# Two-layer vision transformer with windowed attention and expert feed-forward layers

A Trainium2 kernel in raw Bass, and a series of changes to it. Each change is traced through the code, then its result is given.

The kernel embeds 16 images as 592 token rows, kept as five row tiles in `h`, and runs two layers of attention and expert feed-forward over them. TensorE multiplies operands split into high and low float32r parts into the PSUM tensor `ps`. The Vector engine does the norms, the rotation through `turn1` and `turn2`, the softmax centering and division, and the residual adds; ScalarE does the activations, and Pool splits weights, raises variances to a power and adds biases to `h`. SBUF tensors sit at chosen offsets, and the engines are ordered only by the counting semaphores written in the code, including waits of an engine on its own earlier instructions. The second feed-forward layer takes two expert pairs at a time, the first two in straight code and the others in a `Fori` loop on each engine, and the Vector engine then adds the expert sum in `ps` to `h`.

## The inputs

The reference program's inputs, by name, type and shape:

~~~text
x: float32 [16, 3, 96, 96]
cls_tok: float32 [1, 1, 192]
L0_tok_W_proj: float32 [192, 768]
L0_tok_b_proj: float32 [192]
L0_attn_w_qkv: float32 [576, 192]
L0_attn_b_qkv: float32 [576]
L0_attn_w_proj: float32 [192, 192]
L0_attn_b_proj: float32 [192]
L0_ffn_gate_w: float32 [192, 4]
L0_ffn_gate_b: float32 [4]
L0_ffn_gate_center: float32 [4]
L0_ffn_w1: float32 [4, 192, 768]
L0_ffn_b1: float32 [4, 768]
L0_ffn_w2: float32 [4, 768, 192]
L0_ffn_b2: float32 [4, 192]
L1_attn_w_qkv: float32 [192, 576]
L1_attn_w_proj: float32 [192, 192]
L1_attn_b_proj: float32 [192]
L1_ffn_scale: float32 [192]
L1_ffn_gate_w: float32 [16, 192]
L1_ffn_gate_b: float32 [16]
L1_ffn_w1: float32 [16, 192, 384]
L1_ffn_b1: float32 [16, 384]
L1_ffn_w2: float32 [16, 192, 192]
L1_ffn_b2: float32 [16, 192]
~~~

## The kernel

This version passes the check below. Parts that the changes do not touch are left out, as marked.

~~~python
from contextlib import ExitStack
import concourse.bass as bass
from concourse import mybir
F32 = mybir.dt.float32
F32R = mybir.dt.float32r
ALU = mybir.AluOpType
ACT = mybir.ActivationFunctionType
AX_X = mybir.AxisListType.X
P = 128
IMAGES = 16
PATCH = 16
SIDE = 6
CHANNELS = 3
EMBED = 192
REST = EMBED - P
SEQ = SIDE * SIDE + 1
TOKENS = IMAGES * SEQ
HALF = TOKENS // 2
HALF_IMAGES = IMAGES // 2
TILES = (TOKENS + P - 1) // P
LAST = TOKENS - (TILES - 1) * P
PATCH_CHUNKS = CHANNELS * PATCH * PATCH // P
HEADS = 12
HEAD = EMBED // HEADS
HEADS_A = P // HEAD
HEADS_B = HEADS - HEADS_A
TRIO = 3
TRIOS = HEADS // TRIO
VCOLS = TRIO * HEAD + TRIO
STACK = TRIO * SEQ
SCALE = float(HEAD) ** -0.5
# ... lines 32 to 35 left out
TOP = 4
PAIRS = EXPERTS1 // 2
UNITS = 3
LIMIT = 7.0
EPS = 1e-5
WINDOW = 6
FAR = -1e30
EMPTY = -3e38
TAKEN = 3e38
GROUPS = [[0, 1, 2], [3, 4, 5], [6, 7], [8, 9, 10], [11, 12, 13], [14, 15]]
EARLY = dict(ident=P, cos=HALF, sin=HALF, head=HEADS_A, trio=TRIO * HEAD, bqk=6, bv=2, bproj=EMBED)
LATE = dict(b1=EXPERTS0 * CHUNKS0, pair_b1=PAIRS * 2 * UNITS, gate_b=EXPERTS0, center=EXPERTS0,
            gate1_b=EXPERTS1, bproj1=EMBED, scale=EMBED, b2=EXPERTS0 * EMBED)
MULT = dict(gate=2 * EXPERTS0, gate1=2 * EXPERTS1, b2=EMBED, far=HEADS * SEQ, same=STACK, pad=1)
MULT_SPLIT = 2 * EXPERTS0 + 2 * EXPERTS1 + EMBED
def places(widths):
    at, out = 0, {}
    for name, width in widths.items():
        out[name] = (at, at + width)
        at += width
    return out, at
EARLY_AT, EARLY_N = places(EARLY)
LATE_AT, LATE_N = places(LATE)
MULT_AT, MULT_N = places(MULT)
# ... lines 60 to 69 left out
def vit_tower(nc, x, w_embed, start, early, late, mult, att0, att1, ffn0, ffn1, out):
    ctx = ExitStack()
    with ctx:
# ... lines 73 to 75 left out
        def here(name, shape, dtype, at):
            size = 4
            for s in shape[1:]:
                size *= s
            peak[0] = max(peak[0], at + size)
            return nc.alloc_sbuf_tensor_at(name, shape, dtype, offset=at), at + -(-size // 32) * 32
        def keep(name, shape, dtype=F32):
            t, top[0] = here(name, shape, dtype, top[0])
            return t
        def region(size):
            at = top[0]
            top[0] += -(-size // 32) * 32
            return at
        def placed(at, *tensors):
            out_ = []
            for name, shape, dtype in tensors:
                t, at = here(name, shape, dtype, at)
                out_.append(t)
            return out_
        def sem(name):
            return ctx.enter_context(nc.semaphore(name))
        h = keep("h", [P, TILES, EMBED])
        n = keep("n", [P, TILES, EMBED])
        x_hi = keep("x_hi", [P, TOKENS], F32R)
        x_lo = keep("x_lo", [P, TOKENS], F32R)
        x_rest = keep("x_rest", [P, TOKENS], F32R)
        ce = keep("ce", [P, EARLY_N])
        cl = keep("cl", [P, LATE_N])
        cm_hi = keep("cm_hi", [P, MULT_N], F32R)
        cm_lo = keep("cm_lo", [P, MULT_SPLIT], F32R)
        cm_raw = keep("cm_raw", [P, MULT_N])
        stats = keep("stats", [P, TILES, 6])
        moments = keep("moments", [P, TILES, 2])
        spread = keep("spread", [P, TILES])
        square = keep("square", [P, TILES])
        rstd = keep("rstd", [P, TILES])
        minus_half = keep("minus_half", [P, TILES])
        one = keep("one", [P, 1])
        top8 = keep("top8", [P, TILES, 8])
        s0 = keep("s0", [P, TILES, 12])
        s0_left = keep("s0_left", [P, TILES, 12])
        pick0 = keep("pick0", [P, TILES, 8])
        chosen = keep("chosen", [P, TILES, EXPERTS0])
        s1 = keep("s1", [P, TILES, EXPERTS1 + TOP])
        s1_left = keep("s1_left", [P, TILES, EXPERTS1 + TOP])
        pick1 = keep("pick1", [P, TILES, 8])
        gate = keep("gate", [P, TILES, EXPERTS1])
# ... lines 123 to 130 left out
        qz_a = keep("qz_a", [P, IMAGES, STACK])
        qz_b = keep("qz_b", [REST, IMAGES, STACK])
        vb = keep("vb", [STACK, IMAGES, TRIOS, VCOLS])
        r_work = top[0]
        w_raw, px_raw = placed(r_raw, ("w_raw", [P, PATCH_CHUNKS, EMBED], F32),
                               ("px_raw", [P, PATCH_CHUNKS, TOKENS], F32))
        w_split, px_hi, px_lo = placed(r_split, ("w_split", [P, 2, PATCH_CHUNKS, EMBED], F32R),
                                       ("px_hi", [P, PATCH_CHUNKS, TOKENS], F32R),
                                       ("px_lo", [P, PATCH_CHUNKS, TOKENS], F32R))
        (start_rows,) = placed(r_work, ("start_rows", [P, TILES, EMBED], F32))
        (a0_raw,) = placed(r_att_raw, ("a0_raw", [P, ATT0_N], F32))
        (a1_raw,) = placed(r_att_raw, ("a1_raw", [P, ATT1_N], F32))
        (y,) = placed(r_att_raw, ("y", [P, TILES, EMBED], F32))
        (a0,) = placed(r_att_w, ("a0", [P, 2, ATT0_N], F32R))
        (a1,) = placed(r_att_w, ("a1", [P, 2, ATT1_N], F32R))
        (f0_raw,) = placed(r_raw, ("f0_raw", [P, 2, FFN0_N], F32))
        (f1_raw,) = placed(r_raw, ("f1_raw", [P, 2, FFN1_N], F32))
        (f0,) = placed(r_split, ("f0", [P, 2, 2, FFN0_N], F32R))
        up1, down1 = placed(r_split, ("up1", [P, 2, 2, UP1_N], F32R), ("down1", [P, 2, 2, DOWN1_N], F32R))
        kb_at = r_work + IMAGES * EMBED * 4 + 2 * TOKENS * 4
        turn1, turn2 = placed(r_work, ("turn1", [P, TOKENS], F32), ("turn2", [P, TOKENS], F32))
        o_sb, k_a, k_b, kb_a, kb_b, probs, probs_t, o_div, o_max = placed(
            r_work, ("o_sb", [SEQ, IMAGES, EMBED], F32), ("k_a", [P, TOKENS], F32), ("k_b", [REST, TOKENS], F32),
            ("kb_a", [P, IMAGES, HEADS_A, SEQ], F32), ("kb_b", [REST, IMAGES, HEADS_B, SEQ], F32),
            ("probs", [STACK, 2, HEADS, SEQ], F32), ("probs_t", [STACK, 2, TRIOS, STACK], F32),
# ... lines 156 to 167 left out
        ps = ctx.enter_context(nc.psum_tensor("ps", [P, 8, 512], F32))
        def cut(tensor, at, name):
            return tensor[:, at[name][0]:at[name][1]]
        ident = cut(ce, EARLY_AT, "ident")
        def rows_of(t):
            return P if t < TILES - 1 else LAST
        def halves(ap):
            return ap.rearrange("p (a c) -> p a c", a=2)
        def token_out(t):
            return ps[0:rows_of(t), t // 2, (t % 2) * EMBED:(t % 2 + 1) * EMBED]
        full_out = ps[:, 0:2, 0:2 * EMBED]
        last_out = ps[0:LAST, 2, 0:EMBED]
        def full_tiles(tensor):
            return tensor[:, 0:4, :].rearrange("p (a b) c -> p a (b c)", a=2)
        def features(lo, size):
            s = slice(lo, lo + size)
            return [(x_hi[:, s], 0, 0), (x_hi[:, s], 0, 1), (x_rest[:, s], 1, 0),
                    (x_rest[:, s], 1, 1), (x_lo[:, s], 0, 0)]
        def thrice(ap):
            return ap.rearrange("p (b k) -> p b k", k=SEQ).unsqueeze(2).broadcast_to([P, IMAGES, TRIO, SEQ])
        wraw_in, early_in, late_in, mult_in, att0_in, att1_in = (
            sem(s) for s in ("wraw_in", "early_in", "late_in", "mult_in", "att0_in", "att1_in"))
        px_in = [sem(f"px_in{c}") for c in range(PATCH_CHUNKS)]
        f0_in = [sem(f"f0_in{i}") for i in range(2)]
        f1_in = [sem(f"f1_in{i}") for i in range(2)]
        start_in, out_done = sem("start_in"), sem("out_done")
        px_hi_ready, px_lo_ready, embed_done = sem("px_hi_ready"), sem("px_lo_ready"), sem("embed_done")
        blank_ready, h_blank = sem("blank_ready"), sem("h_blank")
        mult_hi_ready, mult_lo_ready = sem("mult_hi_ready"), sem("mult_lo_ready")
        att_hi_ready, att_lo_ready, att1_hi_ready = sem("att_hi_ready"), sem("att_lo_ready"), sem("att1_hi_ready")
        ones_ready = sem("ones_ready")
        h_ready, h_biased = sem("h_ready"), sem("h_biased")
        stats_ready, moments_ready, spread_ready, rstd_ready, n_ready = (
            sem(s) for s in ("stats_ready", "moments_ready", "spread_ready", "rstd_ready", "n_ready"))
        y_ready, square_ready = sem("y_ready"), sem("square_ready")
        turned, x_hi_ready, x_lo_ready = sem("turned"), sem("x_hi_ready"), sem("x_lo_ready")
        A = []
        for layer in range(2):
            A.append({s: sem(f"{s}{layer}") for s in (
                "qk_done", "qk_read", "x3_act", "x3_pool", "x3_dve", "k_ready", "q_ready", "keys_act", "keys_dve", "keys_pool",
                "v_done", "v_ready", "s_done", "max_ready", "s_read", "p_ready", "pt_done", "pt_ready",
                "o_done", "div_ready", "o_ready", "ot_done", "ot_hi", "ot_lo", "proj_done")})
        gate0_done, s0_raw, s0_ready, top0_ready, pick0_ready, left0_ready, chosen_ready = (
            sem(s) for s in ("gate0_done", "s0_raw", "s0_ready", "top0_ready", "pick0_ready", "left0_ready", "chosen_ready"))
        f0_hi_ready, f0_lo_ready, up0_done, hid0_ready, hid0_hi_ready, hid0_lo_ready, down0_done, y0_added, b2_added = (
            sem(s) for s in ("f0_hi_ready", "f0_lo_ready", "up0_done", "hid0_ready", "hid0_hi_ready",
                             "hid0_lo_ready", "down0_done", "y0_added", "b2_added"))
# ... lines 215 to 225 left out
        def _(sp):
# ... lines 227 to 231 left out
            sp.dma_start(a0_raw[:], att0).then_inc(att0_in, 16)
            sp.dma_start(cm_raw[:], mult).then_inc(mult_in, 16)
            sp.dma_start(cl[:], late).then_inc(late_in, 16)
            for e in range(EXPERTS0):
                if e == 0:
# ... lines 237 to 257 left out
        def _(pool):
            def power(stage):
                pool.wait_ge(spread_ready, stage + 1)
                pool.tensor_tensor(rstd[:], spread[:], minus_half[:], ALU.pow).then_inc(rstd_ready, 1)
            def bias_rows(stage, bias, count):
                pool.wait_ge(n_ready, TILES * (stage + 1))
                pool.tensor_tensor(h[:], h[:], bias.unsqueeze(1).broadcast_to([P, TILES, EMBED]),
                                   ALU.add).then_inc(h_biased, 1)
            def three_rest(layer):
                pool.wait_ge(x_lo_ready, 8 * layer + 4)
                pool.tensor_copy(x3_rest[:].rearrange("p b (r k) -> p b r k", r=TRIO), thrice(x_rest[:])
                                 ).then_inc(A[layer]["x3_pool"], 1)
            def keys_rest(layer):
                s = A[layer]
                pool.wait_ge(s["k_ready"], 2)
                pool.wait_ge(s["v_done"], HALF_IMAGES)
                for b in range(0, IMAGES, HALF_IMAGES):
                    kk = k_b[:, b * SEQ:(b + HALF_IMAGES) * SEQ].rearrange("p (b k) -> p b k", k=SEQ)
                    pool.tensor_tensor(
# ... lines 277 to 279 left out
                        .broadcast_to([REST, HALF_IMAGES, HEADS_B, SEQ]),
                        ALU.mult).then_inc(s["keys_pool"], 1)
            def split(raw, hi, lo, hi_sem, hi_count, lo_sem):
                pool.tensor_tensor(hi, raw, one[:, 0:1].broadcast_to(list(raw.shape)), ALU.mult).then_inc(hi_sem, 1)
                pool.wait_ge(hi_sem, hi_count)
                pool.tensor_tensor(lo, raw, hi.bitcast(F32), ALU.subtract).then_inc(lo_sem, 1)
# ... lines 286 to 324 left out
            def split_pair(q, i):
                first = isinstance(i, int)
                pool.wait_ge(f1_in[q], 16 if first else i * 16 + 16)
                if not first:
                    pool.wait_ge(lin_done, i * (2 * UNITS) + UNITS * (q - 1))
                split(f1_raw[:, q, 0:UP1_N], up1[:, q, 0, :], up1[:, q, 1, :], up1_hi,
                      q + 1 if first else i * 2 + (q + 1), up1_lo)
                if not first:
                    pool.wait_ge(down1_done, i * (2 * UNITS) + UNITS * (q - 1))
                split(f1_raw[:, q, UP1_N:], down1[:, q, 0, :], down1[:, q, 1, :], down1_hi,
                      q + 1 if first else i * 2 + (q + 1), down1_lo)
            split_pair(0, 0)
            split_pair(1, 0)
            power(3)
            power(4)
            pool.wait_ge(y_ready, TILES)
            pool.tensor_tensor(h[:], h[:], y[:], ALU.add).then_inc(h_biased, 1)
            with pool.Fori(1, PAIRS // 2) as i:
                split_pair(0, i)
                split_pair(1, i)
        @block.tensor
        def _(pe):
            def mm(o, lhs, rhs, start, stop):
                return pe.matmul(o, lhs, rhs, start=start, stop=stop, skip_group_check=True)
            def turn_rows(stage):
                if stage == 0:
                    pe.wait_ge(early_in, 16)
                for lo, hi, bank in ((0, 3, 3), (3, TILES, 4)):
                    pe.wait_ge(n_ready, TILES * stage + hi)
                    for t in range(lo, hi):
                        m, at = rows_of(t), (t - lo) * P
# ... lines 356 to 361 left out
            def rows_product(w, chunk_at, signal, count):
                for t in range(TILES):
                    passes = features(t * P, rows_of(t))
                    for k, (stat, c, part) in enumerate(passes):
                        at = chunk_at[c]
                        last = mm(token_out(t), stat, w[:, part, at:at + EMBED], k == 0, k == len(passes) - 1)
                    if t >= TILES - 2:
                        last.then_inc(signal, 1)
            def attention(layer, w, chunk, units):
                s = A[layer]
                stage = 2 * layer
                pe.wait_ge(att_lo_ready, layer + 1)
                pe.wait_ge(x_lo_ready, 4 * (stage + 1))
                def queries_keys(u):
                    if u >= 2:
                        pe.wait_ge(s["k_ready"] if layer else s["qk_read"], u - 1)
                    for hf in range(2):
                        for k, (mov, c, part) in enumerate(features(hf * HALF, HALF)):
                            at = c * chunk + u * P
                            last = mm(ps[:, 3 + 2 * (u % 2) + hf, 0:HALF], w[:, part, at:at + P], mov, k == 0, k == 4)
                    last.then_inc(s["qk_done"], 1)
# ... lines 383 to 401 left out
                def scores(g):
# ... lines 403 to 405 left out
                    if g == 0:
                        pe.wait_ge(s["q_ready"], 8)
                        pe.wait_ge(s["keys_act"], KEYS_ACT[layer])
                        if KEYS_ACT[layer] < HEADS_A:
# ... lines 410 to 473 left out
            def down(hi, lo, w_hi, w_lo, first, stop):
                for k, (stat, w) in enumerate(((hi, w_hi), (hi, w_lo), (lo, w_hi))):
                    for t in range(TILES):
                        last = mm(token_out(t), stat[:, t * P:t * P + rows_of(t)], w,
                                  first and k == 0 and t % 2 == 0, stop and k == 2)
                return last
# ... lines 480 to 498 left out
            def down0(u):
                e, c = divmod(u, CHUNKS0)
                pe.wait_ge(hid0_lo_ready, u + 1)
                if c == 0 and e:
                    pe.wait_ge(y0_added, TILES * e)
                at = 2 * HIDDEN0 + c * EMBED
                down(hid0_hi[:, u % 4, :], hid0_lo[:, u % 4, :], f0[:, e % 2, 0, at:at + EMBED],
                     f0[:, e % 2, 1, at:at + EMBED], c == 0, c == CHUNKS0 - 1).then_inc(down0_done, 1)
# ... lines 507 to 534 left out
            def up1_unit(q, col, bank, signal):
                for hf in range(2):
                    for k, (mov, ch, part) in enumerate(features(hf * HALF, HALF)):
                        at = ch * 2 * UNITS * P + col * P
                        last = mm(ps[:, bank + hf, 0:HALF], up1[:, q, part, at:at + P], mov, k == 0, k == 4)
                last.then_inc(signal, 1)
            def down1_unit(slot, count, stop):
                pe.wait_ge(hid1_lo_ready, count)
                q, u = divmod(slot, UNITS)
                at = u * EMBED
                down(hid1_hi[:, slot, :], hid1_lo[:, slot, :], down1[:, q, 0, at:at + EMBED],
                     down1[:, q, 1, at:at + EMBED], False, stop).then_inc(down1_done, 1)
            def two_pairs(i):
                first = isinstance(i, int)
                for slot in range(2 * UNITS):
                    q, u = divmod(slot, UNITS)
                    if u == 0:
                        pe.wait_ge(up1_lo, q + 1 if first else i * 2 + (q + 1))
                    unit = slot if first else i * (2 * UNITS) + slot
                    broadcast_gate(q, u, 0, None if first and slot == 0 else unit * 2)
                    if not (first and slot == 0):
                        pe.wait_ge(glu_ready, unit)
                    up1_unit(q, u, 3, glu_done)
                    broadcast_gate(q, u, 1, unit * 2 + 1)
                    if not (first and slot == 0):
                        pe.wait_ge(lin_ready, unit)
                    up1_unit(q, UNITS + u, 5, lin_done)
                    if not (first and slot < UNITS):
                        if u == 0:
                            pe.wait_ge(down1_lo, q if first else i * 2 + q)
                        down1_unit((slot + UNITS) % (2 * UNITS), slot - UNITS + 1 if first else i * (2 * UNITS) + (slot - UNITS + 1), False)
# ... lines 566 to 572 left out
        def _(act):
            def copy(o, i):
                return act.activation(o, i, ACT.Copy)
            def feature_hi(stage):
                for k, (bank, lo, hi) in enumerate(TURNED):
                    act.wait_ge(turned, 4 * stage + k + 1)
                    m, dst = (REST, x_rest) if k % 2 else (P, x_hi)
                    copy(dst[0:m, lo:hi], ps[0:m, bank, 0:hi - lo]).then_inc(x_hi_ready, 1)
# ... lines 581 to 589 left out
                def soften(g):
                    m = SEQ * len(GROUPS[g])
                    act.wait_ge(s["s_read"], g + 1)
                    act.activation(probs[0:m, g % 2], probs[0:m, g % 2], ACT.Exp, scale=SCALE).then_inc(s["p_ready"], 1)
# ... lines 594 to 629 left out
            feature_hi(1)
            act.wait_ge(late_in, 16)
            for u in range(EXPERTS0 * CHUNKS0):
                act.wait_ge(up0_done, u + 1)
                if u >= 2:
                    act.wait_ge(hid0_lo_ready, u - 1)
                act.activation(halves(hid0[:, u % 2, :]), ps[:, 3 + 2 * (u % 2):5 + 2 * (u % 2), 0:HALF], ACT.Gelu,
                               bias=cl[:, LATE_AT["b1"][0] + u:LATE_AT["b1"][0] + u + 1]).then_inc(hid0_ready, 1)
            feature_hi(2)
            attention(1)
# ... lines 640 to 646 left out
            def two_pairs(i):
                first = isinstance(i, int)
                for slot in range(2 * UNITS):
                    unit = slot if first else i * (2 * UNITS) + slot
                    def keep_gate(hf):
                        act.wait_ge(bc_done, unit * 2 + (hf + 1))
                        if not (first and slot < 2) and hf == 0:
                            act.wait_ge(hid1_ready, unit - 1)
                        copy(gate_bc[:, slot % 2, hf * HALF:(hf + 1) * HALF], ps[:, 7, 0:HALF]).then_inc(bc_ready, 1)
                    keep_gate(0)
                    act.wait_ge(glu_ready, unit + 1)
                    act.activation(act1[:, slot % 2, :], glu[:, slot % 2, :], ACT.Gelu_apprx_sigmoid).then_inc(act1_ready, 1)
                    keep_gate(1)
                    act.wait_ge(hid1_ready, unit + 1)
                    if not first:
                        act.wait_ge(down1_done, unit - (2 * UNITS - 1))
                    copy(hid1_hi[:, slot, :], hid1[:, slot % 2, :]).then_inc(hid1_hi_ready, 1)
# ... lines 664 to 667 left out
        def _(dve):
            sub, add, mult = ALU.subtract, ALU.add, ALU.mult
            def tt(o, a, b, op):
                return dve.tensor_tensor(o, a, b, op)
            def norm(stage):
                dve.wait_ge(h_ready, 2 * (stage + 1))
                for t in range(TILES):
                    dve.bn_stats(stats[:, t, :], h[:, t, :]).then_inc(stats_ready, 1)
                for t in range(TILES):
                    dve.wait_ge(stats_ready, TILES * stage + t + 1)
                    dve.bn_aggr(moments[:, t, :], stats[:, t, :]).then_inc(moments_ready, 1)
                dve.wait_ge(moments_ready, TILES * (stage + 1))
                var = moments[:, :, 1]
                dve.tensor_scalar(spread[:], var, EPS, None, add).then_inc(spread_ready, 1)
                dve.wait_ge(rstd_ready, stage + 1)
                for t in range(TILES):
                    row = dve.tensor_scalar((y if stage == 3 else n)[:, t, :], h[:, t, :], moments[:, t, 0:1], rstd[:, t:t + 1], sub, mult)
                    row.then_inc(y_ready if stage == 3 else n_ready, 1)
                if stage < 3:
                    return
                tt(square[:], var, rstd[:], mult).then_inc(square_ready, 1)
                dve.wait_ge(square_ready, 1)
                tt(square[:], square[:], rstd[:], mult).then_inc(square_ready, 1)
                dve.wait_ge(square_ready, 2)
                dve.tensor_scalar(spread[:], square[:], EPS, None, add).then_inc(spread_ready, 1)
                dve.wait_ge(rstd_ready, 5)
                dve.wait_ge(late_in, 16)
                for t in range(TILES):
                    dve.wait_ge(y_ready, t + 1)
                    dve.scalar_tensor_tensor(out=n[:, t, :], in0=y[:, t, :], scalar=rstd[:, t:t + 1],
                                             in1=cut(cl, LATE_AT, "scale"), op0=mult, op1=mult).then_inc(n_ready, 1)
            def feature_lo(stage):
                for k, (bank, lo, hi) in enumerate(TURNED):
                    dve.wait_ge(x_hi_ready, 4 * stage + k + 1)
                    m = REST if k % 2 else P
                    hi_part = (x_rest if k % 2 else x_hi)[0:m, lo:hi]
                    dst = x_rest[REST:P, lo:hi] if k % 2 else x_lo[:, lo:hi]
                    tt(dst, ps[0:m, bank, 0:hi - lo], hi_part.bitcast(F32), sub).then_inc(x_lo_ready, 1)
            def place_queries(s, qz, rows, hf, make):
                b0 = hf * HALF_IMAGES
                for lo, cnt in ((0, 6), (6, 2)):
                    b = b0 + lo
                    if cnt == 6:
# ... lines 711 to 713 left out
                    else:
                        dst = diagonal(qz, b, 1, 2)
                    make(dst, b, cnt).then_inc(s["q_ready"], 1)
            def diagonal(qz, b, groups, each):
                whole = qz[:, b:b + groups * each, :]
                steps = [list(p) for p in whole.ap]
                return bass.AP(whole.tensor, whole.offset,
                               [steps[0], [each * STACK, groups], [STACK + SEQ, each], [1, SEQ]])
            def place(ap, b, groups, each):
                return ap[:, b * SEQ:(b + groups * each) * SEQ].rearrange("p (g j k) -> p g j k", g=groups, k=SEQ)
            def attention(layer):
# ... lines 725 to 727 left out
                def keys_left():
                    n_act = KEYS_ACT[layer]
                    if n_act < HEADS_A:
                        dve.wait_ge(s["k_ready"], 1)
                        left = HEADS_A - n_act
                        for b in range(0, IMAGES, HALF_IMAGES):
# ... lines 734 to 737 left out
                               ).then_inc(s["keys_dve"], 1)
                def keep_values():
                    trio = cut(ce, EARLY_AT, "trio")[0:STACK]
                    for i in range(HALF_IMAGES):
                        dve.wait_ge(s["v_done"], i + 1)
                        tt(vb[:, 2 * i:2 * i + 2, :, 0:TRIO * HEAD].rearrange("p b g c -> p (b g) c"),
                           ps[0:STACK, 7 * (1 - i % 2), 0:2 * EMBED].rearrange("p (g c) -> p g c", c=TRIO * HEAD),
                           trio.unsqueeze(1).broadcast_to([STACK, 2 * TRIOS, TRIO * HEAD]), mult).then_inc(s["v_ready"], 1)
                if layer == 0:
                    cos = cut(ce, EARLY_AT, "cos").unsqueeze(1).broadcast_to([P, 2, HALF])
                    sin = cut(ce, EARLY_AT, "sin").unsqueeze(1).broadcast_to([P, 2, HALF])
                    def rotate(p):
                        if p == 1:
                            dve.wait_ge(s["k_ready"], 1)
                        if p == 2:
                            dve.wait_ge(s["q_ready"], 4)
                        for k, (dst, table) in enumerate(((turn1, cos), (turn2, sin))):
                            u = 2 * p + k
                            dve.wait_ge(s["qk_done"], u + 1)
                            dve.scalar_tensor_tensor(
                                out=halves(dst[:]), in0=ps[:, 3 + 2 * k:5 + 2 * k, 0:HALF],
                                scalar=ce[:, EARLY_AT["bqk"][0] + u:EARLY_AT["bqk"][0] + u + 1], in1=table,
                                op0=add, op1=mult).then_inc(s["qk_read"], 1)
                        dve.wait_ge(s["qk_read"], 2 * p + 2)
                    dve.wait_ge(blank_ready, 9)
                    rotate(0)
                    tt(k_a[:], turn1[:], turn2[:], add).then_inc(s["k_ready"], 1)
                    keep_values()
                    rotate(1)
                    for hf in range(2):
                        for b, g, e in ((hf * 8, 2, 3), (hf * 8 + 6, 1, 2)):
                            tt(diagonal(qz_a, b, g, e), place(turn1[:], b, g, e), place(turn2[:], b, g, e), add
                               ).then_inc(s["q_ready"], 1)
                    rotate(2)
                    tt(k_b[:], turn1[REST:P, :], turn2[REST:P, :], add).then_inc(s["k_ready"], 1)
                    for hf in range(2):
                        for b, g, e in ((hf * 8, 2, 3), (hf * 8 + 6, 1, 2)):
                            tt(diagonal(qz_b, b, g, e), place(turn1[0:REST, :], b, g, e), place(turn2[0:REST, :], b, g, e), add
                               ).then_inc(s["q_ready"], 1)
                else:
                    dve.wait_ge(s["qk_done"], 1)
                    dve.tensor_copy(halves(k_a[:]), ps[:, 3:5, 0:HALF]).then_inc(s["k_ready"], 1)
                    dve.wait_ge(s["qk_done"], 2)
                    for hf in range(2):
                        for b, g, e in ((0, 2, 3), (6, 1, 2)):
                            dve.tensor_copy(diagonal(qz_a, hf * 8 + b, g, e), place(ps[:, 5 + hf, 0:HALF], b, g, e)
                                            ).then_inc(s["q_ready"], 1)
                    keep_values()
                    dve.wait_ge(s["qk_done"], 3)
                    dve.tensor_copy(halves(k_b[:]), ps[REST:P, 3:5, 0:HALF]).then_inc(s["k_ready"], 1)
                    for hf in range(2):
                        for b, g, e in ((0, 2, 3), (6, 1, 2)):
                            dve.tensor_copy(diagonal(qz_b, hf * 8 + b, g, e), place(ps[0:REST, 3 + hf, 0:HALF], b, g, e)
                                            ).then_inc(s["q_ready"], 1)
                keys_left()
                def center(g):
                    m = SEQ * len(GROUPS[g])
                    sc = ps[0:m, 3 + g % 2, 0:HEADS * SEQ].rearrange("p (h k) -> p h k", k=SEQ)
                    dve.wait_ge(s["s_done"], g + 1)
                    dve.tensor_reduce(o_max[0:m, g % 2, :], sc, AX_X, ALU.max).then_inc(s["max_ready"], 1)
                    dve.wait_ge(s["max_ready"], g + 1)
                    if g >= 2:
                        dve.wait_ge(s["pt_done"], g - 1)
                    tt(probs[0:m, g % 2], sc, o_max[0:m, g % 2, :].unsqueeze(2).broadcast_to([m, HEADS, SEQ]), sub
                       ).then_inc(s["s_read"], 1)
                def divide(g):
                    dve.wait_ge(s["o_done"], g + 1)
                    if g:
                        dve.wait_ge(s["o_ready"], g)
                    group = GROUPS[g]
                    parts = [(0, 2)] + [(2, 1)] * (len(group) == 3)
                    for k, (j, cnt) in enumerate(parts):
                        o = ps[0:SEQ, OUT_BANKS[g % 2][k], 0:cnt * TRIOS * VCOLS].rearrange("p (r c) -> p r c", c=VCOLS)
                        ins = dve.reciprocal(o_div[:, j:j + cnt].rearrange("p b r t -> p (b r) t"), o[:, :, TRIO * HEAD:])
                    ins.then_inc(s["div_ready"], 1)
                    dve.wait_ge(s["div_ready"], g + 1)
                    for k, (j, cnt) in enumerate(parts):
                        o = ps[0:SEQ, OUT_BANKS[g % 2][k], 0:cnt * TRIOS * VCOLS].rearrange("p (r c) -> p r c", c=VCOLS)
                        b = group[0] + j
                        ins = tt(o_sb[:, b:b + cnt, :].rearrange("p b (r t d) -> p (b r) t d", t=TRIO, d=HEAD),
                                 o[:, :, 0:TRIO * HEAD].rearrange("p r (t d) -> p r t d", d=HEAD),
                                 o_div[:, j:j + cnt].rearrange("p b r t -> p (b r) t").unsqueeze(3)
                                 .broadcast_to([SEQ, cnt * TRIOS, TRIO, HEAD]), mult)
                    ins.then_inc(s["o_ready"], 1)
                for g in range(len(GROUPS) + 2):
                    if g < len(GROUPS):
# ... lines 824 to 826 left out
                for k in range(4):
# ... lines 828 to 834 left out
                    if layer:
                        tt(dst, src, hi_part, sub).then_inc(s["ot_lo"], 1)
                    else:
                        at = EARLY_AT["bv"][0] + rest
                        dve.scalar_tensor_tensor(out=dst, in0=src, scalar=ce[0:m, at:at + 1], in1=hi_part, op0=add, op1=sub
                                                 ).then_inc(s["ot_lo"], 1)
                dve.wait_ge(h_biased, layer + 1)
                dve.wait_ge(s["proj_done"], 1)
                tt(full_tiles(h), full_out, full_tiles(h), add).then_inc(h_ready, 1)
                dve.wait_ge(s["proj_done"], 2)
                tt(h[0:LAST, TILES - 1, :], last_out, h[0:LAST, TILES - 1, :], add).then_inc(h_ready, 1)
            dve.memset(h[:, TILES - 1, :], 0.0).then_inc(h_blank, 1)
            dve.wait_ge(px_hi_ready, 1)
            tt(w_split[:, 1], w_raw[:], w_split[:, 0].bitcast(F32), sub).then_inc(px_lo_ready, 1)
            for c in range(PATCH_CHUNKS):
                dve.wait_ge(px_hi_ready, c + 2)
                tt(px_lo[:, c, :], px_raw[:, c, :], px_hi[:, c, :].bitcast(F32), sub).then_inc(px_lo_ready, 1)
            dve.wait_ge(early_in, 16)
            dve.wait_ge(start_in, 16)
            dve.wait_ge(embed_done, 1)
            dve.wait_ge(h_blank, 1)
            tt(full_tiles(h), full_out, full_tiles(start_rows), add).then_inc(h_ready, 1)
            tt(h[0:LAST, TILES - 1, :], last_out, start_rows[0:LAST, TILES - 1, :], add).then_inc(h_ready, 1)
            norm(0)
            feature_lo(0)
# ... lines 860 to 862 left out
            dve.wait_ge(gate0_done, 1)
            dve.wait_ge(late_in, 16)
            def shifted(raw, experts, dst, bias, sem_):
                for lo, hi, m in ((0, 4, P), (4, 5, LAST)):
                    tt(dst[0:m, lo:hi, 0:experts], raw[0:m, lo * experts:hi * experts].rearrange("p (t e) -> p t e", e=experts),
                       bias[0:m].unsqueeze(1).broadcast_to([m, hi - lo, experts]), add).then_inc(sem_, 1)
            shifted(ps[:, 7, :], EXPERTS0, s0, cut(cl, LATE_AT, "gate_b"), s0_raw)
            dve.wait_ge(s0_raw, 2)
            tt(s0[:, :, 0:EXPERTS0], s0[:, :, 0:EXPERTS0],
               cut(cl, LATE_AT, "center").unsqueeze(1).broadcast_to([P, TILES, EXPERTS0]), sub).then_inc(s0_ready, 1)
            def first_ones(scores, picks, left, count, ready, ready_at, tops, picked, lefts):
                dve.wait_ge(ready, ready_at)
# ... lines 875 to 885 left out
            def split_hidden0(u):
                dve.wait_ge(hid0_ready, u + 1)
                if u >= 4:
                    dve.wait_ge(down0_done, u - 3)
                dve.tensor_copy(hid0_hi[:, u % 4, :], hid0[:, u % 2, :]).then_inc(hid0_hi_ready, 1)
                dve.wait_ge(hid0_hi_ready, u + 1)
                tt(hid0_lo[:, u % 4, :], hid0[:, u % 2, :], hid0_hi[:, u % 4, :].bitcast(F32), sub).then_inc(hid0_lo_ready, 1)
            def add_expert(e):
                dve.wait_ge(down0_done, CHUNKS0 * (e + 1))
                for t in range(TILES):
# ... lines 896 to 898 left out
                    dve.scalar_tensor_tensor(out=h[0:m, t, :], in0=token_out(t), scalar=chosen[0:m, t, e:e + 1],
                                             in1=h[0:m, t, :], op0=mult, op1=add).then_inc(y0_added, 1)
                b2 = cut(cl, LATE_AT, "b2").rearrange("p (e c) -> p e c", c=EMBED)
                for t in range(TILES):
# ... lines 903 to 905 left out
                    dve.scalar_tensor_tensor(out=h[0:m, t, :], in0=b2[0:m, e, :], scalar=chosen[0:m, t, e:e + 1],
                                             in1=h[0:m, t, :], op0=mult, op1=add).then_inc(h_ready if last else b2_added, 1)
            for u in range(EXPERTS0 * CHUNKS0):
                if u % CHUNKS0 == 1 and u > CHUNKS0:
# ... lines 910 to 917 left out
            b1 = cut(cl, LATE_AT, "pair_b1")
            dve.tensor_scalar(lin_b1[:], b1, 1.0, None, add).then_inc(lin_b1_ready, 1)
            dve.wait_ge(gate1_done, 1)
            shifted(ps[:, 7, :], EXPERTS1, s1, cut(cl, LATE_AT, "gate1_b"), s1_ready)
            first_ones(s1, pick1, s1_left, TOP, s1_ready, 2, top1_ready, pick1_ready, left1_ready)
            tt(among[:], s1_left[:, :, 0:EXPERTS1], s1[:, :, 0:EXPERTS1], ALU.not_equal).then_inc(among_ready, 1)
            tt(gate[:], s1[:, :, 0:EXPERTS1], top8[:, :, 0:1].broadcast_to([P, TILES, EXPERTS1]), sub).then_inc(gap_ready, 1)
            dve.wait_ge(exp_ready, 1)
            dve.wait_ge(among_ready, 1)
            tt(gate[:], gate[:], among[:], mult).then_inc(weigh_ready, 1)
            dve.wait_ge(weigh_ready, 1)
            dve.tensor_reduce(gate_sum[:], gate[:], AX_X, add).then_inc(gsum_ready, 1)
            dve.wait_ge(gsum_ready, 1)
            dve.reciprocal(gate_sum[:], gate_sum[:]).then_inc(grec_ready, 1)
            dve.wait_ge(grec_ready, 1)
            tt(gate[:], gate[:], gate_sum[:].unsqueeze(2).broadcast_to([P, TILES, EXPERTS1]), mult).then_inc(gate_ready, 1)
            dve.wait_ge(gt_hi, 1)
            tt(gate_t[32:32 + EXPERTS1, 0:4 * P], ps[0:EXPERTS1, 3, 0:4 * P], gate_t[0:EXPERTS1, 0:4 * P].bitcast(F32), sub
# ... lines 936 to 940 left out
            def hidden_lo(slot, count):
                dve.wait_ge(hid1_hi_ready, count)
                tt(hid1_lo[:, slot, :], hid1[:, slot % 2, :], hid1_hi[:, slot, :].bitcast(F32), sub).then_inc(hid1_lo_ready, 1)
            def two_pairs(i):
                first = isinstance(i, int)
                for slot in range(2 * UNITS):
                    q, u = divmod(slot, UNITS)
                    unit = slot if first else i * (2 * UNITS) + slot
                    col = q * 2 * UNITS + u
                    at = LATE_AT["pair_b1"][0] + col
                    def column(tensor, k):
                        if first:
                            return tensor[:, k:k + 1]
                        return tensor[:, bass.ds(i * (4 * UNITS) + k, 1)]
                    if not (first and slot < 2):
                        dve.wait_ge(act1_ready, unit - 1)
                    dve.wait_ge(glu_done, unit + 1)
                    dve.tensor_scalar(halves(glu[:, slot % 2, :]), ps[:, 3:5, 0:HALF], column(cl, at), LIMIT, add, ALU.min
                                      ).then_inc(glu_ready, 1)
                    dve.wait_ge(lin_done, unit + 1)
                    dve.tensor_scalar(halves(lin[:, slot % 2, :]), ps[:, 5:7, 0:HALF], column(lin_b1, col + UNITS),
                                      LIMIT + 1.0, add, ALU.min).then_inc(lin_ready, 1)
                    if not (first and slot == 0):
                        hidden_lo((slot - 1) % (2 * UNITS), unit)
                    dve.wait_ge(act1_ready, unit + 1)
                    dve.wait_ge(lin_ready, unit + 1)
                    dve.scalar_tensor_tensor(out=prod[:], in0=lin[:, slot % 2, :], scalar=1.0 - LIMIT, in1=act1[:, slot % 2, :],
                                             op0=ALU.max, op1=mult).then_inc(prod_ready, 1)
                    dve.wait_ge(prod_ready, unit + 1)
                    dve.wait_ge(bc_ready, unit * 2 + 2)
                    tt(hid1[:, slot % 2, :], prod[:], gate_bc[:, slot % 2, :], mult).then_inc(hid1_ready, 1)
            two_pairs(0)
            with dve.Fori(1, PAIRS // 2) as i:
                two_pairs(i)
            hidden_lo(2 * UNITS - 1, UNITS * PAIRS)
            dve.wait_ge(h_biased, 3)
            dve.wait_ge(down1_done, UNITS * PAIRS)
            tt(full_tiles(n), full_out, full_tiles(h), add).then_inc(result_ready, 1)
            tt(n[0:LAST, TILES - 1, :], last_out, h[0:LAST, TILES - 1, :], add).then_inc(result_ready, 1)
TURNED = [(3, 0, 3 * P), (5, 0, 3 * P), (4, 3 * P, TOKENS), (6, 3 * P, TOKENS)]
OUT_BANKS = [(7, 0), (1, 2)]
KEYS_ACT = [HEADS_A, 5]
GATE_ROWS = 32 + EXPERTS1
def kernel(x, cls_tok, L0_tok_W_proj, L0_tok_b_proj, L0_attn_w_qkv, L0_attn_b_qkv, L0_attn_w_proj,
           L0_attn_b_proj, L0_ffn_gate_w, L0_ffn_gate_b, L0_ffn_gate_center, L0_ffn_w1, L0_ffn_b1,
           L0_ffn_w2, L0_ffn_b2, L1_attn_w_qkv, L1_attn_w_proj, L1_attn_b_proj, L1_ffn_scale,
           L1_ffn_gate_w, L1_ffn_gate_b, L1_ffn_w1, L1_ffn_b1, L1_ffn_w2, L1_ffn_b2):
    import numpy as np
# ... lines 989 to 992 left out
    def chunked(w):
        return np.stack([w[:P], np.concatenate([w[P:], w[P:]])], axis=1)
    def rows(v):
        return np.broadcast_to(v.reshape(1, -1), (P, v.size))
# ... lines 997 to 1003 left out
    start = np.concatenate([np.tile(start, (IMAGES, 1)), np.zeros((TILES * P - TOKENS, EMBED), f32)])
# ... lines 1005 to 1010 left out
    cos, sin = (np.tile(t, (P // HEAD, HALF_IMAGES)) for t in (cos, sin))
# ... lines 1012 to 1036 left out
    def paired(a, b):
        out_ = []
        for lo in (0, EMBED):
            out_ += [a[..., lo:lo + P], b[..., lo:lo + P], a[..., lo + P:lo + EMBED], b[..., lo + P:lo + EMBED]]
        return np.concatenate(out_, axis=-1)
# ... lines 1042 to 1058 left out
    far[0:SEQ] = np.tile(np.where(np.abs(pos[:, None] - pos[None, :]) > WINDOW, f32(FAR), f32(0)), (1, HEADS))
    same = np.zeros((P, STACK), f32)
    same[0:SEQ] = np.tile(np.eye(SEQ, dtype=f32), (1, TRIO))
# ... lines 1062 to 1066 left out
    args = {k: nc.dram_tensor(f"in_{k}", v.shape, F32, kind="ExternalInput").ap() for k, v in given.items()}
    out = nc.dram_tensor("out_0", (TOKENS, EMBED), F32, kind="ExternalOutput").ap()
# ... lines 1069 to 1072 left out
~~~

## The check

Each version is built for the chip and then run in the instruction-level simulator with its race detector on. The run must end, and the outputs must be finite and agree with the reference within bounds. A version can fail by a data race (a PSUM bank conflict among them), a semaphore race, a deadlock, NaN or inf, wrong values, a read of memory that it has not written, or a refusal by the build. The simulator fills memory that was never written with NaN and refuses most reads of bytes that still belong to an earlier tile.

## Change 1, to the kernel above

~~~diff
--- before.py
+++ after.py
@@ -802,8 +802,6 @@
                        ).then_inc(s["s_read"], 1)
                 def divide(g):
                     dve.wait_ge(s["o_done"], g + 1)
-                    if g:
-                        dve.wait_ge(s["o_ready"], g)
                     group = GROUPS[g]
                     parts = [(0, 2)] + [(2, 1)] * (len(group) == 3)
                     for k, (j, cnt) in enumerate(parts):
@@ -973,7 +971,6 @@
             with dve.Fori(1, PAIRS // 2) as i:
                 two_pairs(i)
             hidden_lo(2 * UNITS - 1, UNITS * PAIRS)
-            dve.wait_ge(h_biased, 3)
             dve.wait_ge(down1_done, UNITS * PAIRS)
             tt(full_tiles(n), full_out, full_tiles(h), add).then_inc(result_ready, 1)
             tt(n[0:LAST, TILES - 1, :], last_out, h[0:LAST, TILES - 1, :], add).then_inc(result_ready, 1)
~~~

The change removes the wait on `o_ready` at the start of `divide` and the wait on `h_biased` before the two final adds. Two things are to be checked: whether the reciprocals of `divide(g)` write `o_div` only after the multiplies of `divide(g - 1)` have read it, and whether Pool's add of `y` into `h` is complete before the final adds read `h`.

In `divide(3)` the reciprocals fill `o_div`, the `div_ready` wait for 4 covers them, and two multiplies then read `o_div[:, 0:2]` and `o_div[:, 2:3]`; only the second signals, through `o_ready`. `o_div` has no `g % 2` index, so the first reciprocal of `divide(4)` writes `o_div[:, 0:2]` again. In front of it stands `dve.wait_ge(s["o_done"], g + 1)`, with 5. That counts TensorE output for group 4 in banks 7 and 0, while group 3 is read from banks 1 and 2; it reports nothing about `o_div`.

A `center` between two divides would cover the multiplies by its own `max_ready` wait. But `center` indexes `GROUPS[g]`, so trips 6 and 7 of `range(len(GROUPS) + 2)` hold none. Queue order is not completion, and the write of `o_div` is unordered against the multiply's read.

Pool's add into `h` precedes its `Fori`. TensorE's trip i = 1 waits for `up1_lo` at 3, which only a later Pool split gives, and `down1_done` stands at 3 until then. That place holds.

Verdict: it fails with a data race.

Result: the version failed with a data race.

~~~text
RaceCondition: Single-core race (core 0)
WRITE(o_div_107) without proper synchronization with prior op READ(o_div_107) which is DVE instruction #80, but this WRITE is only synchronized with DVE instructions through #79.
Prior Instruction I-2988 : DVE TensorTensor wait:S[div_ready0]>=4 out=[dt.float32@o_sb_100_set+1536:[[3072, 37], [1, 384]]] in=[dt.float32@ps_set+512:[[4096, 37], [51, 8], [1, 48]], dt.float32@o_div_107_set:[[36, 37], [1, 24], [0, 16]]] op=AluOpType.mult 
Current Instruction I-2991 : DVE Reciprocal wait:S[o_done0]>=5 out=[dt.float32@o_div_107_set:[[36, 37], [1, 24]]] in=[dt.float32@ps_set+3632:[[4096, 37], [51, 8], [1, 3]]] 
~~~

## Change 2, to the kernel above

~~~diff
--- before.py
+++ after.py
@@ -747,10 +747,6 @@
                     cos = cut(ce, EARLY_AT, "cos").unsqueeze(1).broadcast_to([P, 2, HALF])
                     sin = cut(ce, EARLY_AT, "sin").unsqueeze(1).broadcast_to([P, 2, HALF])
                     def rotate(p):
-                        if p == 1:
-                            dve.wait_ge(s["k_ready"], 1)
-                        if p == 2:
-                            dve.wait_ge(s["q_ready"], 4)
                         for k, (dst, table) in enumerate(((turn1, cos), (turn2, sin))):
                             u = 2 * p + k
                             dve.wait_ge(s["qk_done"], u + 1)
~~~

The change removes from `rotate` the waits on `k_ready` and `q_ready` that came before the second and third rotations. Two things are to be checked: whether `rotate(1)` writes `turn1` and `turn2` only after the add into `k_a` has read them, and whether `rotate(2)` writes them only after the four adds into `qz_a` have read them.

`rotate(0)` fills `turn1` and `turn2`, the add into `k_a` reads both, and `keep_values()` follows with `HALF_IMAGES` = 8 multiplies, each behind a `v_done` count. Their products alternate between banks 7 and 0, so product i = 2 reuses the bank that multiply i = 0 reads, and the passing kernel's ordering of that reuse is untouched. Once `v_done` reaches 3, a Vector instruction queued behind the `k_a` add is complete; the queue is strict FIFO, so that add is complete before `rotate(1)` writes.

`rotate(1)` ends with a wait for `qk_read` at 4. Four adds into `qz_a` then read `turn1` and `turn2`, each raising `q_ready`. Next comes `rotate(2)` with u = 4, behind `dve.wait_ge(s["qk_done"], u + 1)`, a wait for 5.

In `queries_keys(4)` TensorE waits for `qk_read` at u - 1 = 3. The third count comes from `rotate(1)` writing `turn1`, ahead of all four adds. So `qk_done` can reach 5 while the first add still reads columns 0 to 221 of `turn1`, and the new write covers all 592 columns.

Verdict: it fails with a data race.

Result: the version failed with a data race.

~~~text
RaceCondition: Single-core race (core 0)
WRITE(turn1_98) without proper synchronization with prior op READ(turn1_98) which is DVE instruction #45, but this WRITE is only synchronized with DVE instructions through #44.
Prior Instruction I-2924 : DVE TensorTensor wait:S[qk_read0]>=4 out=[dt.float32@qz_a_79_set:[[1776, 128], [333, 2], [148, 3], [1, 37]]] in=[dt.float32@turn1_98_set:[[592, 128], [1, 222]], dt.float32@turn2_99_set:[[592, 128], [1, 222]]] op=AluOpType.add  update:S[q_ready0]++1
[cut]
~~~

## Change 3, to the kernel above

~~~diff
--- before.py
+++ after.py
@@ -973,7 +973,6 @@
             with dve.Fori(1, PAIRS // 2) as i:
                 two_pairs(i)
             hidden_lo(2 * UNITS - 1, UNITS * PAIRS)
-            dve.wait_ge(h_biased, 3)
             dve.wait_ge(down1_done, UNITS * PAIRS)
             tt(full_tiles(n), full_out, full_tiles(h), add).then_inc(result_ready, 1)
             tt(n[0:LAST, TILES - 1, :], last_out, h[0:LAST, TILES - 1, :], add).then_inc(result_ready, 1)
~~~

The change removes the Vector engine's wait for `h_biased` to reach 3 before the two final adds into `n`. Two things are to be checked: whether `down1_done` can reach `UNITS * PAIRS` only after Pool has passed its add of `y` into `h`, and whether that add's writes to `h` have landed when the final adds read them.

Pool runs `split_pair(0, 0)` and `split_pair(1, 0)`, which bring `up1_lo` to 2, then the two powers, then the add of `y` into `h`, then `pool.Fori(1, PAIRS // 2)`. On TensorE, `two_pairs(0)` issues `down1_unit` in its slots 3, 4 and 5 only, so `down1_done` gains 3. Trip i = 1 opens at u = 0 with a wait for `up1_lo` at `i * 2 + (q + 1)` = 3. The third count comes from `split_pair(0, 1)`, behind the add in Pool's program. `UNITS * PAIRS` counts three units for every pair, those of the loop included, so `down1_done` cannot reach it before that wait has passed.

The add and the split both cover 128 partitions. The Trainium skill's "GPSIMD Engine Reference" says that each core starts an instruction after finishing its share of the one before, and that completion needs all eight cores with their writes drained. The third `up1_lo` therefore follows every core's share of the add. From there `up1_lo`, TensorE's matmuls and `down1_done` lead to the Vector wait that remains, and the final adds read the finished `h`.

Verdict: it passes the check.

Result: the version passed the check.

## Change 4, on top of change 3

~~~diff
--- before.py
+++ after.py
@@ -107,7 +107,7 @@
         stats = keep("stats", [P, TILES, 6])
         moments = keep("moments", [P, TILES, 2])
         spread = keep("spread", [P, TILES])
-        square = keep("square", [P, TILES])
+        mean2 = keep("mean2", [P, TILES])
         rstd = keep("rstd", [P, TILES])
         minus_half = keep("minus_half", [P, TILES])
         one = keep("one", [P, 1])
@@ -140,7 +140,6 @@
         (start_rows,) = placed(r_work, ("start_rows", [P, TILES, EMBED], F32))
         (a0_raw,) = placed(r_att_raw, ("a0_raw", [P, ATT0_N], F32))
         (a1_raw,) = placed(r_att_raw, ("a1_raw", [P, ATT1_N], F32))
-        (y,) = placed(r_att_raw, ("y", [P, TILES, EMBED], F32))
         (a0,) = placed(r_att_w, ("a0", [P, 2, ATT0_N], F32R))
         (a1,) = placed(r_att_w, ("a1", [P, 2, ATT1_N], F32R))
         (f0_raw,) = placed(r_raw, ("f0_raw", [P, 2, FFN0_N], F32))
@@ -199,7 +198,6 @@
         h_ready, h_biased = sem("h_ready"), sem("h_biased")
         stats_ready, moments_ready, spread_ready, rstd_ready, n_ready = (
             sem(s) for s in ("stats_ready", "moments_ready", "spread_ready", "rstd_ready", "n_ready"))
-        y_ready, square_ready = sem("y_ready"), sem("square_ready")
         turned, x_hi_ready, x_lo_ready = sem("turned"), sem("x_hi_ready"), sem("x_lo_ready")
         A = []
         for layer in range(2):
@@ -336,9 +334,6 @@
             split_pair(0, 0)
             split_pair(1, 0)
             power(3)
-            power(4)
-            pool.wait_ge(y_ready, TILES)
-            pool.tensor_tensor(h[:], h[:], y[:], ALU.add).then_inc(h_biased, 1)
             with pool.Fori(1, PAIRS // 2) as i:
                 split_pair(0, i)
                 split_pair(1, i)
@@ -677,25 +672,24 @@
                     dve.wait_ge(stats_ready, TILES * stage + t + 1)
                     dve.bn_aggr(moments[:, t, :], stats[:, t, :]).then_inc(moments_ready, 1)
                 dve.wait_ge(moments_ready, TILES * (stage + 1))
-                var = moments[:, :, 1]
-                dve.tensor_scalar(spread[:], var, EPS, None, add).then_inc(spread_ready, 1)
+                mean, var = moments[:, :, 0], moments[:, :, 1]
+                if stage < 3:
+                    dve.tensor_scalar(spread[:], var, EPS, None, add).then_inc(spread_ready, 1)
+                else:
+                    tt(mean2[:], mean, mean, mult).then_inc(moments_ready, 1)
+                    dve.wait_ge(moments_ready, TILES * (stage + 1) + 1)
+                    dve.scalar_tensor_tensor(out=spread[:], in0=var, scalar=EPS, in1=mean2[:], op0=add, op1=add
+                                             ).then_inc(spread_ready, 1)
                 dve.wait_ge(rstd_ready, stage + 1)
+                if stage == 3:
+                    dve.wait_ge(late_in, 16)
                 for t in range(TILES):
-                    row = dve.tensor_scalar((y if stage == 3 else n)[:, t, :], h[:, t, :], moments[:, t, 0:1], rstd[:, t:t + 1], sub, mult)
-                    row.then_inc(y_ready if stage == 3 else n_ready, 1)
-                if stage < 3:
-                    return
-                tt(square[:], var, rstd[:], mult).then_inc(square_ready, 1)
-                dve.wait_ge(square_ready, 1)
-                tt(square[:], square[:], rstd[:], mult).then_inc(square_ready, 1)
-                dve.wait_ge(square_ready, 2)
-                dve.tensor_scalar(spread[:], square[:], EPS, None, add).then_inc(spread_ready, 1)
-                dve.wait_ge(rstd_ready, 5)
-                dve.wait_ge(late_in, 16)
-                for t in range(TILES):
-                    dve.wait_ge(y_ready, t + 1)
-                    dve.scalar_tensor_tensor(out=n[:, t, :], in0=y[:, t, :], scalar=rstd[:, t:t + 1],
-                                             in1=cut(cl, LATE_AT, "scale"), op0=mult, op1=mult).then_inc(n_ready, 1)
+                    if stage < 3:
+                        dve.tensor_scalar(n[:, t, :], h[:, t, :], moments[:, t, 0:1], rstd[:, t:t + 1], sub, mult
+                                          ).then_inc(n_ready, 1)
+                    else:
+                        dve.scalar_tensor_tensor(out=n[:, t, :], in0=h[:, t, :], scalar=rstd[:, t:t + 1],
+                                                 in1=cut(cl, LATE_AT, "scale"), op0=mult, op1=mult).then_inc(n_ready, 1)
             def feature_lo(stage):
                 for k, (bank, lo, hi) in enumerate(TURNED):
                     dve.wait_ge(x_hi_ready, 4 * stage + k + 1)
@@ -747,10 +741,6 @@
                     cos = cut(ce, EARLY_AT, "cos").unsqueeze(1).broadcast_to([P, 2, HALF])
                     sin = cut(ce, EARLY_AT, "sin").unsqueeze(1).broadcast_to([P, 2, HALF])
                     def rotate(p):
-                        if p == 1:
-                            dve.wait_ge(s["k_ready"], 1)
-                        if p == 2:
-                            dve.wait_ge(s["q_ready"], 4)
                         for k, (dst, table) in enumerate(((turn1, cos), (turn2, sin))):
                             u = 2 * p + k
                             dve.wait_ge(s["qk_done"], u + 1)
@@ -802,8 +792,6 @@
                        ).then_inc(s["s_read"], 1)
                 def divide(g):
                     dve.wait_ge(s["o_done"], g + 1)
-                    if g:
-                        dve.wait_ge(s["o_ready"], g)
                     group = GROUPS[g]
                     parts = [(0, 2)] + [(2, 1)] * (len(group) == 3)
                     for k, (j, cnt) in enumerate(parts):
~~~

The change computes the last `norm` straight from `h` using `mean2`, drops `y` and Pool's add of it into `h`, and removes waits from `rotate` and `divide`. Two things are to be checked: whether `n` and the final sum still equal what the reference defines, and whether `turn1`, `turn2` and `o_div` are each overwritten only after their earlier readers have finished.

In the version it starts from, `norm(3)` forms `y` as (`h` - mean) times `rstd`, scales `y` into `n`, and Pool adds `y` to `h`. The new lines scale `h` itself with no mean subtracted, and the add of `y` is gone, so `n` and the final sum both change value. That fault sits behind `dve.wait_ge(h_ready, 2 * (stage + 1))` with 8, a count that includes both attention layers' adds into `h`.

In `attention(0)`, `rotate(1)` ends by waiting for `qk_read` at 4, and four adds into `qz_a` then read `turn1` and `turn2`. `rotate(2)` follows with u = 4 and waits only for `qk_done` at 5. TensorE's `queries_keys(4)` needs `qk_read` at 3, the count raised when `rotate(1)` wrote `turn1`, ahead of the four adds. The rewrite of `turn1` is therefore unordered against the first add's read.

`o_div` is exposed too: with no `center` between them, `divide(4)` rewrites what `divide(3)` reads, behind `o_done` alone. But `divide` comes after the rotations in `attention(0)`, so the race on `turn1` is met first.

Verdict: it fails with a data race.

Result: the version failed with a data race.

~~~text
RaceCondition: Single-core race (core 0)
WRITE(turn1_97) without proper synchronization with prior op READ(turn1_97) which is DVE instruction #45, but this WRITE is only synchronized with DVE instructions through #44.
Prior Instruction I-2919 : DVE TensorTensor wait:S[qk_read0]>=4 out=[dt.float32@qz_a_79_set:[[1776, 128], [333, 2], [148, 3], [1, 37]]] in=[dt.float32@turn1_97_set:[[592, 128], [1, 222]], dt.float32@turn2_98_set:[[592, 128], [1, 222]]] op=AluOpType.add  update:S[q_ready0]++1
[cut]
~~~
